# A change to a kernel

A Trainium2 kernel in raw Bass. Each change is traced through the code before it is run; then its result is given, and at the end why.

## The inputs

From the reference program:

~~~python
kernel_name = 'mk_perceiver_d2_seqx_r4_c3dc92'
~~~

The reference program's inputs, by name, type and shape:

~~~text
x: float32 [1, 128, 512]
ctx_2048: float32 [1, 12544, 512]
itok_BxS_0_1023: int32 [1, 128]
L0_xattn_W_kvc: float32 [512, 128]
L0_xattn_W_dq: float32 [512, 192]
L0_xattn_W_uq: float32 [192, 2048]
L0_xattn_W_qr: float32 [192, 1024]
L0_xattn_W_uk: float32 [128, 2048]
L0_xattn_W_kr: float32 [128, 64]
L0_xattn_W_uv: float32 [128, 2048]
L0_xattn_W_o: float32 [2048, 512]
L0_attn_proj_w: float32 [512, 512]
L0_attn_proj_b: float32 [512]
L0_attn_qkv_w: float32 [1536, 512]
L0_attn_qkv_b: float32 [1536]
L0_attn_attn_out_w: float32 [512, 512]
L0_attn_attn_out_b: float32 [512]
L0_attn_ln_g: float32 [512]
L0_attn_ln_b: float32 [512]
L0_attn_in_proj_w: float32 [2048, 512]
L0_attn_conv_w: float32 [1024, 4]
L0_attn_conv_b: float32 [1024]
L0_attn_x_proj_w: float32 [160, 1024]
L0_attn_dt_proj_w: float32 [1024, 128]
L0_attn_dt_proj_b: float32 [1024]
L0_attn_A_log: float32 [1024, 16]
L0_attn_D: float32 [1024]
L0_attn_out_proj_w: float32 [512, 1024]
L0_ffn_w1: float32 [1408, 512]
L0_ffn_w2: float32 [1408, 512]
L0_ffn_w3: float32 [512, 1408]
L1_xattn_wq: float32 [512, 512]
L1_xattn_bq: float32 [512]
L1_xattn_wkv: float32 [1024, 512]
L1_xattn_bkv: float32 [1024]
L1_xattn_wp: float32 [512, 512]
L1_xattn_bp: float32 [512]
L1_attn_wq_a: float32 [512, 384]
L1_attn_q_a_ln_w: float32 [384]
L1_attn_wq_b: float32 [384, 3072]
L1_attn_wkv_a: float32 [512, 192]
L1_attn_kv_a_ln_w: float32 [128]
L1_attn_wkv_b: float32 [128, 4096]
L1_attn_wo: float32 [2048, 512]
L1_ffn_router_w: float32 [32, 512]
L1_ffn_e_bias: float32 [32]
L1_ffn_W_gate: float32 [32, 512, 256]
L1_ffn_W_up: float32 [32, 512, 256]
L1_ffn_W_down: float32 [32, 256, 512]
L1_ffn_shared_gate: float32 [512, 512]
L1_ffn_shared_up: float32 [512, 512]
L1_ffn_shared_down: float32 [512, 512]
~~~

## The kernel

This version passes the check below. Parts that the changes do not touch are left out, as marked.

~~~python
from contextlib import ExitStack
import numpy as np
import concourse.bass as bass
from concourse import mybir
ALU = mybir.AluOpType
ACT = mybir.ActivationFunctionType
F32 = mybir.dt.float32
I32 = mybir.dt.int32
U32 = mybir.dt.uint32
F32R = mybir.dt.float32r
BF16 = mybir.dt.bfloat16
F16 = mybir.dt.float16
AX = mybir.AxisListType.X
P = 128
D = 512
KC = D // P
H = 16
LK = 12544
WIN = 9
TB = 8
NB = P // TB
WK = WIN * TB
# ... lines 23 to 26 left out
NS = 16
NE = 32
CAP = 5
# ... lines 30 to 51 left out
L1X_K = dict(h=(14336, 16384), l=(18432, 20480), qh=8192, ql=8704)
L1X_R = dict(kh=25344, kl=27392, vh=38528, vl=40576, ch=(29440, 31488), cl=(33536, 35584), mrow=24320, ones=24832,
# ... lines 54 to 66 stand in the diff
SLOTS = len(MOE_W["ring"])
GROUPS = 8
PER = 4
# ... lines 70 to 72 left out
        self.sem, self.names, self.n = sem, names, 0
        self.at = {name: i + 1 for i, name in enumerate(names)}
        assert len(self.at) == len(names)
    def done(self, name):
        assert self.names[self.n] == name, (self.names[self.n], name)
        self.n += 1
        return self.sem, 1
    def __getitem__(self, name):
        return self.sem, self.at[name]
PE_STEPS = [
    "xT0 q_latent0 q_nope0 q_rope0 q_abs0 g0 g1 g2 g3 g4 g5 g6 g7 g8 kc kr krT kb S0 PT0 oc oh0 y0",
# ... lines 84 to 106 stand in the diff
            return st.enter_context(nc.sbuf_tensor(name, shape, dt))
        def sem(name):
            return st.enter_context(nc.semaphore(name))
        big = sb("big", [P, BIG])
        base = nc.sbuf_base - 4 * BIG
        def half_tensor(name, off, *shape):
            return nc.alloc_sbuf_tensor_at(name, [P, *shape], F32R, offset=base + 4 * off)
# ... lines 114 to 123 left out
        key_l = [half_tensor(f"key_l_{k}", o, 4, KB) for k, o in enumerate(L1X_K["l"])]
        q_h = half_tensor("q_h", L1X_K["qh"], 4, P)
        q_l = half_tensor("q_l", L1X_K["ql"], 4, P)
# ... lines 127 to 132 stand in the diff
        cst = sb("cst", [P, 721])
        ones = sb("ones", [P, P])
        cols = sb("cols", [P, 204])
        sc = sb("sc", [P, 128])
        bn = sb("bn", [P, 6])
        var = sb("var", [P, 16])
        rstd = sb("rstd", [P, 16])
        mhalf = sb("mhalf", [P, 2])
        seg_i = sb("seg_i", [P, 1 + P], I32)
        idx = sb("idx", [P, WIN], U32)
        pk = st.enter_context(nc.psum_tensor("pk", [P, 8, 512], F32))
        ident = cst[:, 0:128]
        ropeT = cst[:, 128:256]
        before = cst[:, 256:384]
        causal = cst[:, 384:512]
        ropet = cst[:, 512:640]
        same = cst[:, 640:712]
        jrow = cst[:, 712:721]
        def R(off, *shape, rows=P):
            n = 1
            for s in shape:
                n *= s
            v = big[0:rows, off:off + n]
            if len(shape) == 1:
                return v
            names = "abcd"[:len(shape)]
            return v.rearrange(f"p ({' '.join(names)}) -> p {' '.join(names)}",
                               **dict(zip(names, shape)))
# ... lines 161 to 174 left out
        pe_s = Steps(sem("pe_steps"), PE_STEPS)
        act_s = Steps(sem("act_steps"), ACT_STEPS)
        dve_s = Steps(sem("dve_steps"), DVE_STEPS)
        dve_chain = sem("dve_chain")
        act_chain = sem("act_chain")
        var_ready = sem("var_ready")
        rstd_ready = sem("rstd_ready")
        consts_set = sem("consts_set")
        gathered = sem("gathered")
        gathered2 = sem("gathered2")
# ... lines 185 to 191 stand in the diff
        wv_split = sem("wv_split")
        wk_upper = sem("wk_upper_written")
# ... lines 194 to 249 left out
        def slot_gate_up(e):
            return R(MOE_W["ring"][e % SLOTS], KC, 512)
        def slot_down(e):
            return R(MOE_W["ring"][e % SLOTS] + GU, 2, 512)
        L = loads
        block = st.enter_context(nc.Block())
        @block.sync
        def _(sp):
            def load(dst, name, group):
                sp.dma_start(dst, A[name]).then_inc(L[group], 16)
# ... lines 260 to 320 left out
            sp.dma_start(R(w["rows"], 1024), A["rows4"].broadcast_to([P, 1024])).then_inc(L["l1x_wp"], 16)
# ... lines 322 to 355 left out
            sp.wait_ge(proj_done, PROJECTED)
            w = L1A_W
# ... lines 358 to 369 stand in the diff
                if b in (7, 9, 11, 13):
                    if b == 7:
                        sp.wait_ge(s_done, 4 * BLOCKS)
                        for odd in range(2):
                            sp.wait_ge(k_spilled[odd], 16 * ((BLOCKS + 1 - odd) // 2))
                            sp.wait_ge(v_spilled[odd], 16 * values_spilled_by(BLOCKS - 1 - (BLOCKS - 1 - odd) % 2))
# ... lines 376 to 416 stand in the diff
                    load_down(e)
            sp.wait_ge(*dve_s["x6"])
            sp.dma_start(out, xres[:, :]).then_inc(stored, 16)
            sp.wait_ge(stored, 16)
        @block.gpsimd
# ... lines 422 to 430 stand in the diff
            g2 = R(L0X_T["g2"], WIN, P)
# ... lines 432 to 469 left out
            for b in range(BLOCKS):
# ... lines 471 to 478 left out
                if b >= 1:
# ... lines 480 to 487 stand in the diff
            def turn(dst, src, n=P):
                return nc.tensor.transpose(dst, src, ident[0:n, 0:n])
            def turn_x(k, bank, src=xn, name=None):
                pe.wait_ge(*dve_s[f"xn{k}"])
                for c in range(KC):
                    m = turn(pk[:, bank, c * P:(c + 1) * P], src[:, c * P:(c + 1) * P])
                m.then_inc(*pe_s.done(f"xT{k}"))
            def project_T(bank, w, x, cols_, kcs, m0=0):
                for m_ in range(cols_):
                    for c in range(kcs):
                        m = mm(pk[:, bank + m_ // 4, (m_ % 4) * P:(m_ % 4 + 1) * P],
                               w[:, c, (m0 + m_) * P:(m0 + m_ + 1) * P], x[:, c, :],
                               start=(c == 0), stop=(c == kcs - 1))
                return m
            def project(bank, w, x, n, kcs, n0=0, start=True, stop=True):
                for c in range(kcs):
                    m = mm(pk[:, bank, 0:n], x[:, c, :], w[:, c, n0:n0 + n],
                           start=(start and c == 0), stop=(stop and c == kcs - 1),
                           skip_group_check=not (start and stop))
                return m
            def bank4(b, h, rows=P, n=P):
                return pk[0:rows, b + h // 4, (h % 4) * n:(h % 4 + 1) * n]
# ... lines 510 to 539 left out
            qc = R(w["dq"], 2, P, rows=96)
# ... lines 541 to 556 left out
            qn = R(t["qn"], H, P)
# ... lines 558 to 603 left out
            qa, qr, krT = R(t["qa"], NB, P), R(t["qr"], NB, P), R(t["krT"], WIN, P)
# ... lines 605 to 773 left out
            def scores(b, g):
# ... lines 775 to 780 left out
                for k, (q, x) in enumerate(((q_h, key_h), (q_l, key_h), (q_h, key_l))):
                    for j in range(4):
                        r = slice(32 * j, 32 * j + 32)
                        m = mm(pk[:, j, 0:n], q[r, g, :], x[b % 2][r, g, 0:n], start=(k == 0), stop=(k == 2),
                               skip_group_check=True)
                m.then_inc(s_done, 1)
            def turned_scores(T):
# ... lines 788 to 792 left out
                for j in range(4):
                    r = slice(32 * j, 32 * j + 32)
                    mm(pk[:, (4 * T + j) % 7, :], ones_r[r, :], neg_max_rows[r, :], start=True, stop=False,
                       skip_group_check=True)
# ... lines 797 to 802 left out
            def weigh(T):
# ... lines 804 to 807 left out
                for g in range(4):
                    for j in range(4):
                        h = 4 * g + j
                        m = mm(pk[32 * j:32 * j + 32, 7, g * P:(g + 1) * P], v_old[b % 2][:, kt, 32 * h:32 * h + 32],
                           p_T[T % 2][:, j, g * P:(g + 1) * P], start=(T == 0 and g == 0), stop=(T == NT - 1),
                           skip_group_check=True)
# ... lines 814 to 825 left out
            pe.wait_ge(*dve_s["xT4"])
            project_T(1, R(t["wqT"], KC, D), xT, 4, KC).then_inc(*pe_s.done("q4"))
            pe.wait_ge(*dve_s["q4"])
# ... lines 829 to 845 left out
            pe.wait_ge(*dve_s["xm4"])
# ... lines 847 to 849 left out
            m.then_inc(*pe_s.done("m4"))
            pe.wait_ge(*act_s["wpT4"])
            pe.wait_ge(*dve_s["m4"])
# ... lines 853 to 865 left out
            pe.wait_ge(*dve_s["o4"])
            for c in range(KC):
                m = turn(pk[:, 1, c * P:(c + 1) * P], xn[:, c * P:(c + 1) * P])
            m.then_inc(*pe_s.done("oT4"))
            pe.wait_ge(*dve_s["oT4"])
            project(2, R(w["wpT"], KC, D), xT, D, KC).then_inc(*pe_s.done("y4"))
            w, t = L1A_W, L1A_T
# ... lines 873 to 935 stand in the diff
                       R(t["g"], NE * CAP), start=True, stop=True)
            m.then_inc(*pe_s.done("xg6"))
            pe.wait_ge(*dve_s["gw6"])
# ... lines 939 to 960 stand in the diff
                pe.wait_ge(h_done, q + 1)
                for c in range(2):
                    m = turn(pk[:, 5, c * P:(c + 1) * P], hh[:, c, :])
                m.then_inc(hT_done, 1)
            def down(q):
                for j in range(PER):
                    e = PER * q + j
                    pe.wait_ge(down_in[e % SLOTS], 16 * (e // SLOTS + 1))
# ... lines 969 to 976 left out
            def combine(q):
                pe.wait_ge(y_copied, q + 1)
                mm(pk[:, 7, :], gwT[:, q, :], Y, start=False, stop=(q == GROUPS - 1),
# ... lines 980 to 991 stand in the diff
            def copy(dst, src):
                return nc.scalar.activation(dst, src, ACT.Copy)
            def two(name, off, bank, n=512, rows=P):
                act.wait_ge(*pe_s[name])
                return copy(R(off + 2 * n, 2, n, rows=rows), pk[0:rows, bank + 2:bank + 4, 0:n])
            t = L0X_T
            two("q_nope0", t["qn"], 2).then_inc(*act_s.done("qn0"))
            act.wait_ge(L["wv"], 16)
            copy(wv_h[:, :, :], R(FILL["raw_v"], KC, D)).then_inc(wv_upper, 1)
# ... lines 1001 to 1006 left out
            for j in (1, 3, 5, 7):
                act.wait_ge(*pe_s[f"g{j}"])
                copy(gT[:, j, :], pk[:, (6 + j) % 8, :]).then_inc(*act_s.done(f"g{j}"))
# ... lines 1010 to 1012 left out
            def fill_high(i):
                act.wait_ge(fill_loaded[i % 3], 16 * (i // 3 + 1))
                copy(fill_h[i % 3][:, :, :], fill_raw[i % 3]).then_inc(fill_upper, 1)
            def fill_take(i):
# ... lines 1017 to 1019 left out
                copy(fill_out[i % 3], pk[:, fill_bank(i), :]).then_inc(fill_copied, 1)
# ... lines 1021 to 1093 left out
            def decay(c, half):
                dA = R(t["dA"] + (c % 2) * 2048, NS, P)
                for s in range(8 * half, 8 * half + 8):
                    m = nc.scalar.activation(dA[:, s, :], dl[:, c, :], ACT.Exp,
                                             scale=cols[:, 76 + c * NS + s:77 + c * NS + s])
# ... lines 1099 to 1119 left out
            scale = float(32.0 ** -0.5)
            def ctx_high(b):
# ... lines 1122 to 1125 left out
                nc.scalar.activation(ctx_h[b % 2][:, 0:nt], ctx_raw[b % 2][:, 0:nt], ACT.Copy).then_inc(ctx_upper, 1)
            def take(b, what, g):
# ... lines 1128 to 1141 left out
                if what == "k":
                    act.wait_ge(proj_copied, i + 1)
                    copy(key_h[b % 2][:, g, 0:n], k_new[b % 2][:, g, 0:n]).then_inc(key_upper, 1)
            def weights(T):
# ... lines 1146 to 1150 left out
                nc.scalar.activation(p_T[T % 2][:, 0, :], pk[:, b0, :], ACT.Exp, scale=scale).then_inc(exp_done, 1)
# ... lines 1152 to 1160 left out
            act.wait_ge(*pe_s["wqT4"])
            copy(R(t["wqT"], 4, 512)[:, 2:4], pk[:, 2:4, :]).then_inc(*act_s.done("wqT4"))
# ... lines 1163 to 1169 left out
            copy(R(L1X_W["wpT"] + 1024, 2, 512), pk[:, 2:4, :]).then_inc(*act_s.done("wpT4"))
            for T in range(NT):
                weights(T)
# ... lines 1173 to 1202 stand in the diff
            for q in range(GROUPS):
                act.wait_ge(gu_done, q + 1)
                if q >= 1:
                    act.wait_ge(h_done, q)
                nc.scalar.activation(eg, pk[:, 3 + q % 2, 0:256], ACT.Silu).then_inc(eg_done, 1)
# ... lines 1208 to 1210 left out
                copy(hT, pk[:, 5, 0:256]).then_inc(hTc_done, 1)
        @block.vector
        def _(dve):
            V = nc.vector
            n_chain = [0]
            def link(ins):
                n_chain[0] += 1
                ins.then_inc(dve_chain, 1)
                dve.wait_ge(dve_chain, n_chain[0])
            def step(ins, name):
                ins.then_inc(*dve_s.done(name))
                dve.wait_ge(*dve_s[name])
            def two(name, off, bank, n=512, rows=P, key=None):
                dve.wait_ge(*pe_s[name])
                step(V.tensor_copy(R(off, 2, n, rows=rows), pk[0:rows, bank:bank + 2, 0:n]), key)
            def layernorm(n, src, dst, key):
# ... lines 1227 to 1229 left out
                V.tensor_scalar(var[:, n:n + 1], sc[:, k + 1:k + 2], 1e-5, None, ALU.add).then_inc(var_ready, 1)
                dve.wait_ge(rstd_ready, n + 1)
                ins = V.tensor_scalar(dst, src, sc[:, k:k + 1], rstd[:, n:n + 1], ALU.subtract, ALU.mult)
                step(ins, key) if key else link(ins)
            def copy_xT(k, bank):
                dve.wait_ge(*pe_s[f"xT{k}"])
                step(V.tensor_copy(xT[:, :, :].rearrange("p a b -> p (a b)"), pk[:, bank, :]), f"xT{k}")
            def bc(ap, *shape):
                return ap.broadcast_to(list(shape))
            w, t = L0X_W, L0X_T
            V.memset(ones[:, :], 1.0).then_inc(consts_set, 1)
# ... lines 1241 to 1261 left out
                m = V.tensor_copy(R(t["qa"], NB, H, TB)[:, :, 4 * b:4 * b + 4, :].rearrange("p b h t -> p h b t"),
                                  pk[:, 2 + b, :].rearrange("p (h b t) -> p h b t", h=4, b=NB))
# ... lines 1264 to 1323 left out
            def banks(b, n):
                return pk[:, b:b + n // 4, :].rearrange("p b (h t) -> p (b h) t", h=4)
# ... lines 1326 to 1352 left out
            step(V.tensor_copy(R(t["pT"], 2, 512), pk[:, 0:2, :]), "PT1")
# ... lines 1354 to 1412 left out
            for c in range(DC):
                dA, hs = R(t["dA"] + (c % 2) * 2048, NS, P), R(t["dB"][c % 3], NS, P)
# ... lines 1415 to 1465 left out
            dve.wait_ge(*pe_s["wqT4"])
# ... lines 1467 to 1470 left out
            dve.wait_ge(*pe_s["q4"])
# ... lines 1472 to 1476 left out
            step(V.tensor_tensor(q_l[:, :, :], qT, q_h[:, :, :].bitcast(F32), ALU.subtract), "q4s")
            for b in range(BLOCKS):
                for g in range(4):
                    dve.wait_ge(s_done, 4 * b + g + 1)
                    V.tensor_reduce(peak[:, b, 4 * g:4 * g + 4], pk[:, 0:4, 0:KEYS[b]], AX, ALU.max).then_inc(max_done, 1)
# ... lines 1482 to 1487 stand in the diff
            link(V.tensor_copy(neg_max_h[:, :], sc[:, 32:48]))
            link(V.tensor_tensor(sc[:, 48:64], sc[:, 32:48], neg_max_h[:, :].bitcast(F32), ALU.subtract))
            parts = xn[:, :].rearrange("p (g j r) -> p g j r", g=4, j=4)
            link(V.tensor_copy(parts[:, :, :, 0], sc[:, 32:48].rearrange("p (g j) -> p g j", g=4)))
            link(V.tensor_tensor(parts[:, :, :, 0], parts[:, :, :, 0], sc[:, 48:64].rearrange("p (g j) -> p g j", g=4), ALU.subtract))
            step(V.tensor_copy(parts[:, :, :, 1], sc[:, 48:64].rearrange("p (g j) -> p g j", g=4)), "xm4")
            dve.wait_ge(*pe_s["m4"])
            step(V.tensor_copy(neg_max_rows[:, :], pk[:, 4, :]), "m4")
# ... lines 1496 to 1506 left out
            heads = xn[:, :].rearrange("p (h d) -> p h d", h=H)
            link(V.tensor_tensor(heads, pk[:, 0, :].rearrange("p (h d) -> p h d", h=H), bc(sc[:, 16:32].unsqueeze(2), P, H, 32), ALU.mult))
            link(V.tensor_tensor(xn[:, :], xn[:, :], R(w["rows"], D), ALU.add))
            fake_quant([xn[:, :]], 32, "o4")
# ... lines 1511 to 1518 stand in the diff
            V.tensor_scalar(var[:, 5:6], sc[:, 9:10], 1e-5, None, ALU.add).then_inc(var_ready, 1)
# ... lines 1520 to 1564 stand in the diff
                link(V.tensor_reduce(sc[:, 32 + 8 * k:40 + 8 * k], p3[:, hs, :], AX, ALU.add))
# ... lines 1566 to 1575 stand in the diff
            V.tensor_scalar(var[:, 8:9], sc[:, 9:10], 1e-5, None, ALU.add).then_inc(var_ready, 1)
            dve.wait_ge(rstd_ready, 8)
            step(V.tensor_scalar(xn[:, :], xres[:, :], sc[:, 8:9], rstd[:, 8:9], ALU.subtract, ALU.mult), "xn6")
            copy_xT(6, 0)
            sm = t["sm"]
            score, selm, biased = R(sm, NE), R(sm + 64, NE), R(sm + 32, NE)
            msk8 = R(t["msk"], 8, 8)
            dve.wait_ge(*act_s["rt6"])
            dve.wait_ge(L["router"], 48)
            link(V.tensor_tensor(biased, score, R(w["eb"], NE), ALU.add))
# ... lines 1586 to 1615 left out
            step(V.tensor_tensor(selm, above, level, ALU.add), "sel6")
            wsel = R(sm + 256, NE)
            link(V.tensor_tensor(wsel, score, selm, ALU.mult))
            link(V.tensor_reduce(sc[:, 16:17], wsel, AX, ALU.add))
# ... lines 1620 to 1641 stand in the diff
            for q in range(GROUPS):
                dve.wait_ge(eg_done, q + 1)
# ... lines 1644 to 1649 stand in the diff
                V.tensor_copy(Y, pk[:, 6, :]).then_inc(y_copied, 1)
            dve.wait_ge(cb_done, GROUPS)
            step(V.tensor_tensor(xres[:, :], pk[:, 7, :], xres[:, :], ALU.add), "x6")
def _chunks(a, p=P):
    k, n = a.shape
    return np.ascontiguousarray(a.reshape(k // p, p, n).transpose(1, 0, 2)).reshape(p, -1)
def _swapped(a):
    return np.concatenate([a, a[..., 32:], a[..., :32]], axis=-1)
# ... lines 1658 to 1662 left out
def kernel(**inputs):
# ... lines 1664 to 1666 left out
    cc = np.concatenate
# ... lines 1668 to 1674 left out
    ropet = rope[:P]
# ... lines 1676 to 1681 stand in the diff
    a["qr"] = _chunks(_swapped(I[p + "qr"].reshape(192, H, 64)).reshape(192, -1), 96)
    a["uk"] = np.ascontiguousarray(I[p + "uk"].reshape(P, H, P).transpose(2, 1, 0)).reshape(P, -1)
# ... lines 1684 to 1709 left out
    a["rows4"] = cc([I[p + "bkv"][D:], I[p + "bp"]])[None]
    p = "L1_attn_"
# ... lines 1712 to 1718 stand in the diff
    a["kbv"] = np.ascontiguousarray(kb[:, :, P:]).reshape(P, -1)
    a["wo5"] = _chunks(I[p + "wo"])
# ... lines 1721 to 1739 left out
~~~

## The check

Each version is built for the chip and then run in the instruction-level simulator with its race detector on. The run must end, and the outputs must be finite and agree with the reference within bounds. A version can fail by a data race, a semaphore race, a deadlock, NaN or inf, wrong values, a read of memory that it has not written, or a refusal by the build. The simulator fills memory that was never written with NaN and refuses most reads of bytes that still belong to an earlier tile.

## Change 1, to the kernel above

~~~diff
--- before.py
+++ after.py
@@ -54,13 +54,13 @@
              mh=24960)
 FILL = dict(raw_v=40576, raw=(42624, 43136, 43648), h=(44160, 44672, 45184), l=(45696, 46208, 46720),
             out=(47232, 47744, 48256))
-L1A_W = dict(qbn=25344, qbp=31488, qa=37632, kva=39168, kbk=40192, kbv=44800, wo=0)
-L1A_T = dict(ql=23552, qlT=23936, ckv=24320, kT=24576, kpe=24832, sq=24960, qn=25344, kn=27392, p=29440,
-             qp=31488, v=33536, rows=47872)
-MOE_W = dict(su=31488, sg=44800, router=46848, eb=46976, sd=29440,
-             ring=(8192, 11264, 14336, 17408, 20480, 35584, 38656, 41728, 0, 3072))
-MOE_T = dict(xg=25344, big=33536, gw=33536, gwT=34560, sm=23552, g=23872, sgt=24032, eg=24544, hh=24800, hT=25056,
-             msk=47008, y=48096)
+L1A_W = dict(qbn=25344, qbp=31488, qa=34560, kva=36096, kbk=37120, kbv=39168, wo=0)
+L1A_T = dict(ql=23552, qlT=23936, ckv=24320, kT=24576, kpe=24960, kn=34560, mask=36608, qc=37120, qs=38144, qn=25344,
+             p=29440, v=27392, pT=25344, o=29440, rows=47872, ropes=48384, ident=48640)
+MOE_W = dict(su=39680, sg=37632, router=48384, eb=48512, sd=25344,
+             ring=(8192, 11264, 14336, 17408, 20480, 41728, 44800, 31488, 34560, 0, 3072, 28416, 38656))
+MOE_T = dict(xg=27392, big=48608, gw=6144, gwT=7168, sm=23552, g=23872, sgt=24032, eg=24544, hh=24800, hT=25056,
+             msk=48544, y=47872)
 BIG = 48768
 SLOT = 3072
 GU = 2048
@@ -84,23 +84,23 @@
     "xT1 h1 qk1 v1 gam0 S1 PT1 c1 ao1 gam1 xT2 u2 gam2 z2 dt2 bc2 dl2 B2 C2 ys0 ys1 ys2 ys3 ys4 ys5 ys6 ys7 y2",
     "xT3 x13 x23 y3",
     "wqT4 xT4 q4 wpT4 m4 oq4 den4 oT4 y4",
-    "xT5 ql5 ckv5 qlT5 kT5 qn5 qp5 kn5 S5 v5 PT5 o5 y5",
-    "xT6 rt6 sg6 su6 pos6 xg6 gt6 sd6"]
+    "xT5 ckv5 ql5 kT5 qlT5 kn5 qn5 qp5a qp5b S5a S5b v5 PT5a PT5b o5a o5b y5",
+    "xT6 rt6 sg6 pos6 xg6 gt6 su6 sd6"]
 ACT_STEPS = [
     "qn0 qa0 g1 g3 g5 g7 kb P0 PT0 oc oh0",
     "P1 wr0 wr1 z2 cs2 wt0 Bb2 y_exp2 eA2 wr2 dA0 dA1 dA2 dA3 dA4 dA5 dA6 dA7 wt1 wt2",
     "e3",
     "wqT4 wpT4 on4",
-    "qn5 kn5 v5 P5a P5b PT5 o5",
-    "xz6 rt6 sg6 gz6 xg6 gt6"]
+    "kn5 qn5 P5a P5b v5 PT5a o5a",
+    "z6 gz6 rt6 sg6 xg6 gt6"]
 DVE_STEPS = [
     "xn0 xT0 idx qc0 qn0 qr0 qa0 g0 g2 g4 g6 g8 kc kr krT kb sub0 P0 PT0 oc oh0 x1",
     "xn1 xT1 h1 wsum0 qk1 v1 gam0 sub1 P1 PT1 c1 wsum1 ao1 xn2 xT2 gam1 wsum2 wc0 gam2 u2 conv2 wc1 dtbc2 "
     "dlin2 sp2 Bb2 delta2 ud2 sc0 hc0 sc1 hc1 sc2 hc2 sc3 hc3 sc4 hc4 sc5 hc5 sc6 hc6 sc7 hc7 y2s y2 wc2 x2",
     "xn3 xT3 wq4 h3 x3",
-    "wqT4 xn4 xT4 q4 q4s wp4_0 wp4_1 wp4_2 wp4_3 xm4 m4 o4 oT4 x4",
-    "xn5 xT5 ql5 kpe5 kT5 qn5 qp5 kn5 sub5a sub5b v5 P5a P5b PT5 o5 x5",
-    "xn6 xT6 sel6 sg6 pick6 gw6 xg6 gt6 x6"]
+    "wqT4 xn4 xT4 q4 q4s wp4_0 wp4_1 wp4_2 wp4_3 xb4 xm4 m4 o4 oT4 x4",
+    "xn5 xT5 kpe5 kT5 ql5 qlT5 kn5 mask5 qn5 qp5a qp5b sub5a sub5b P5a P5b PT5b o5b x5",
+    "xn6 xT6 sel6 pick6 gw6 xg6 gt6 sg6 x6"]
 def build(nc, A, out):
     with ExitStack() as st:
         def sb(name, shape, dt=F32):
@@ -127,6 +127,8 @@
         neg_max_rows = half_tensor("neg_max_rows", r["mrow"], 512)
         ones_r = half_tensor("ones_r", r["ones"], P)
         neg_max_h = half_tensor("neg_max_h", r["mh"], H)
+        ident_r = half_tensor("ident_r", L1A_T["ident"], P)
+        mask_r = half_tensor("mask_r", L1A_T["mask"], 4, P)
         xres = sb("xres", [P, D])
         xn = sb("xn", [P, D])
         xT = sb("xT", [P, KC, P])
@@ -185,7 +187,7 @@
         loads = {n: sem("ld_" + n) for n in (
             "x cst seg l0x_a l0x_b l0x_c l0x_d l0x_o cols rows0 wv l0a_a l0a_b l0a_c l0a_d l0a_o w1 w2 w3 l1x_wq l1x_wp l1x_k "
             "ctx0 ctx1 l1a_q l1a_k l1a_o router shared shared_d").split()}
-        gate_up_in = [sem(f"ld_gate_up{s}") for s in range(SLOTS)]
+        gate_up_in = [[sem(f"ld_gate_up_{part}{s}") for s in range(SLOTS)] for part in "ab"]
         down_in = [sem(f"ld_down{s}") for s in range(SLOTS)]
         stored = sem("stored")
         wv_upper = sem("wv_upper_written")
@@ -358,12 +360,13 @@
             load(R(w["qa"], 1536), "qa5", "l1a_q")
             load(R(w["kva"], 1024), "kva", "l1a_q")
             load(R(w["qbn"], 6144), "qbn", "l1a_q")
-            load(R(w["qbp"], 6144), "qbp", "l1a_q")
+            load(R(w["qbp"], 3072), "qbp", "l1a_q")
             for b in range(2, BLOCKS):
                 fetch(b)
                 if b == 3:
                     sp.wait_ge(*dve_s["xm4"])
                     sp.dma_start(R(L1A_T["rows"], D), A["rows5"].broadcast_to([P, D])).then_inc(L["l1a_k"], 16)
+                    load(R(L1A_T["ropes"], 256), "ropes", "l1a_k")
                     load(R(w["kbk"], 2048), "kbk", "l1a_k")
                 if b == 5:
                     load(R(w["kbv"], 2048), "kbv", "l1a_k")
@@ -376,41 +379,45 @@
                     o = 2048 * ((b - 7) // 2)
                     sp.dma_start(R(w["wo"] + o, 2048), A["wo5"][:, o:o + 2048]).then_inc(L["l1a_o"], 16)
             moe = A["moe"]
-            def load_gate_up(e):
-                sp.dma_start(slot_gate_up(e), moe[e, :, 0:GU]).then_inc(gate_up_in[e % SLOTS], 16)
+            def load_gate_up(e, part):
+                cs = slice(2 * part, 2 * part + 2)
+                sp.dma_start(slot_gate_up(e)[:, cs, :], moe[e, :, 1024 * part:1024 * part + 1024].rearrange(
+                    "p (c n) -> p c n", c=2)).then_inc(gate_up_in[part][e % SLOTS], 16)
             def load_down(e):
                 sp.dma_start(slot_down(e), moe[e, :, GU:SLOT]).then_inc(down_in[e % SLOTS], 16)
+            def load_expert(e):
+                load_gate_up(e, 0)
+                load_gate_up(e, 1)
+                load_down(e)
             sp.wait_ge(*dve_s["x4"])
-            for e in range(5):
-                load_gate_up(e)
-                load_down(e)
-            sp.wait_ge(*pe_s["qp5"])
-            load_gate_up(5)
-            load_down(5)
+            for e in range(7):
+                load_expert(e)
+            sp.wait_ge(*pe_s["qp5b"])
+            load_expert(7)
             w = MOE_W
-            sp.wait_ge(*pe_s["kn5"])
-            for e in (6, 7):
-                load_gate_up(e)
-                load_down(e)
-            sp.wait_ge(*pe_s["S5"])
-            load(R(w["su"], 2048), "suw", "shared")
+            sp.wait_ge(*pe_s["S5b"])
+            load_expert(8)
             sp.wait_ge(*pe_s["v5"])
             load(R(w["router"], 128), "router", "router")
             sp.dma_start(R(w["eb"], NE), A["ebias"].broadcast_to([P, NE])).then_inc(L["router"], 16)
             sp.dma_start(R(MOE_T["msk"], 64), A["moec"].broadcast_to([P, 64])).then_inc(L["router"], 16)
             load(R(w["sg"], 2048), "sgw", "shared")
-            sp.wait_ge(*pe_s["PT5"])
+            load(R(w["su"], 2048), "suw", "shared")
+            sp.wait_ge(*pe_s["o5b"])
             load(R(w["sd"], 2048), "sdw", "shared_d")
             sp.wait_ge(*pe_s["y5"])
-            for e in (8, 9):
-                load_gate_up(e)
-                load_down(e)
+            for e in (9, 10, 11):
+                load_expert(e)
             for q in range(GROUPS):
                 freed = [e for e in range(PER * q + SLOTS, PER * q + SLOTS + PER) if e < NE]
                 if freed:
                     sp.wait_ge(gu_done, q + 1)
-                for e in freed:
-                    load_gate_up(e)
+                for part in range(2):
+                    for e in freed:
+                        load_gate_up(e, part)
+                if q == 0:
+                    sp.wait_ge(*pe_s["su6"])
+                    load_expert(12)
                 if freed:
                     sp.wait_ge(dn_done, q + 1)
                 for e in freed:
@@ -422,9 +429,9 @@
         def _(pool):
             nc.gpsimd.memset(mhalf[:, :], -0.5).then_inc(consts_set, 1)
             pool.wait_ge(consts_set, 2)
-            def inverse_root(n, c, k=1):
+            def inverse_root(n, c):
                 pool.wait_ge(var_ready, n + 1)
-                nc.gpsimd.tensor_tensor(rstd[:, c:c + k], var[:, c:c + k], mhalf[:, 0:k], ALU.pow).then_inc(rstd_ready, 1)
+                nc.gpsimd.tensor_tensor(rstd[:, c:c + 1], var[:, c:c + 1], mhalf[:, 0:1], ALU.pow).then_inc(rstd_ready, 1)
             inverse_root(0, 0)
             pool.wait_ge(*dve_s["idx"])
             g = R(L0X_T["g"], WIN, D)
@@ -480,8 +487,9 @@
                     key_low_parts(b - 1)
             key_low_parts(BLOCKS - 1)
             inverse_root(5, 5)
-            inverse_root(6, 6, 2)
-            inverse_root(7, 8)
+            inverse_root(6, 6)
+            inverse_root(7, 7)
+            inverse_root(8, 8)
         @block.tensor
         def _(pe):
             mm = nc.tensor.matmul
@@ -873,63 +881,88 @@
             turn_x(5, 0)
             pe.wait_ge(*dve_s["xT5"])
             pe.wait_ge(L["l1a_q"], 64)
+            project(2, R(w["kva"], KC, 256), xT, 256, KC).then_inc(*pe_s.done("ckv5"))
             project(1, R(w["qa"], KC, 384), xT, 384, KC).then_inc(*pe_s.done("ql5"))
-            project(2, R(w["kva"], KC, 256), xT, 256, KC).then_inc(*pe_s.done("ckv5"))
+            pe.wait_ge(*dve_s["kpe5"])
+            turn(pk[:, 3, 0:P], R(t["ckv"], P))
+            for c in range(2):
+                m = turn(pk[:, 3, (1 + c) * P:(2 + c) * P], R(t["kpe"], 2, P)[:, c, :])
+            m.then_inc(*pe_s.done("kT5"))
+            pe.wait_ge(L["l1a_k"], 64)
+            pe.wait_ge(*dve_s["kT5"])
+            ckT, qlT = R(t["kT"], 3, P), R(t["qlT"], 3, P)
+            kbk = R(w["kbk"], 1, 2048)
+            project_T(4, kbk, ckT, 8, 1)
             pe.wait_ge(*dve_s["ql5"])
-            ql = R(t["ql"], 3, P)
             for c in range(3):
-                m = turn(pk[:, 3, c * P:(c + 1) * P], ql[:, c, :])
+                m = turn(pk[:, 2, c * P:(c + 1) * P], R(t["ql"], 3, P)[:, c, :])
             m.then_inc(*pe_s.done("qlT5"))
-            pe.wait_ge(*dve_s["kpe5"])
-            turn(pk[:, 4, 0:P], R(t["ckv"], P))
-            turn(pk[:, 4, P:2 * P], R(t["kpe"], P)).then_inc(*pe_s.done("kT5"))
-            pe.wait_ge(*dve_s["kT5"])
-            qlT = R(t["qlT"], 3, P)
+            project_T(6, kbk, ckT, 8, 1, m0=8).then_inc(*pe_s.done("kn5"))
+            pe.wait_ge(*dve_s["qlT5"])
             project_T(0, R(w["qbn"], 3, 2048), qlT, H, 3).then_inc(*pe_s.done("qn5"))
-            project_T(4, R(w["qbp"], 3, 2048), qlT, H, 3).then_inc(*pe_s.done("qp5"))
+            pe.wait_ge(*dve_s["kn5"])
+            wqp = R(w["qbp"], 3, 1024)
+            project_T(4, wqp, qlT, 4, 3).then_inc(*pe_s.done("qp5a"))
+            project_T(5, wqp, qlT, 4, 3, m0=4).then_inc(*pe_s.done("qp5b"))
+            def place(h):
+                return 8 * (h // 8) + 4 * (h % 2) + (h % 8) // 2
+            qn, kn, qc5, qs5 = R(t["qn"], H, P), R(t["kn"], H, P), R(t["qc"], 8, P), R(t["qs"], 8, P)
             pe.wait_ge(*dve_s["qn5"])
             pe.wait_ge(*act_s["qn5"])
-            ckT = R(t["kT"], 2, P)
-            pe.wait_ge(L["l1a_k"], 48)
-            project_T(0, R(w["kbk"], 1, 2048), ckT, H, 1).then_inc(*pe_s.done("kn5"))
-            pe.wait_ge(*dve_s["kn5"])
             pe.wait_ge(*act_s["kn5"])
-            qn, qp, kn = R(t["qn"], H, P), R(t["qp"], H, P), R(t["kn"], H, P)
-            for h in range(H):
-                mm(bank4(0, h), qn[:, h, :], kn[:, h, :], start=True, stop=False)
-                m = mm(bank4(0, h), qp[:, h, :], ckT[:, 1, :], start=False, stop=True)
-            m.then_inc(*pe_s.done("S5"))
+            pe.wait_ge(*dve_s["mask5"])
+            for k, half in enumerate("ab"):
+                heads = range(8 * k, 8 * k + 8)
+                for b in range(2):
+                    if k:
+                        pe.wait_ge(*dve_s["qp5b"])
+                    mm(pk[:, 2 + 2 * k + b, :], ident_r[:, :], mask_r[:, :, :], start=True, stop=False, skip_group_check=True)
+                for h in heads:
+                    mm(bank4(2, place(h)), qn[:, h, :], kn[:, h, :], start=False, stop=False, skip_group_check=True)
+                pe.wait_ge(*dve_s["qp5" + half])
+                for q_part, c in ((qc5, 1), (qs5, 2)):
+                    for h in heads:
+                        r = slice(64 * (h % 2), 64 * (h % 2) + 64)
+                        m = mm(bank4(2, place(h)), q_part[r, h // 2, :], ckT[r, c, :], start=False, stop=(c == 2),
+                               skip_group_check=True)
+                m.then_inc(*pe_s.done("S5" + half))
             for b in range(4):
-                m = mm(pk[:, 4 + b, :], ckT[:, 0, :], R(w["kbv"], 2048)[:, b * 512:(b + 1) * 512], start=True, stop=True)
+                m = mm(pk[:, (6 + b) % 8, :], ckT[:, 0, :], R(w["kbv"], 2048)[:, b * 512:(b + 1) * 512], start=True, stop=True)
             m.then_inc(*pe_s.done("v5"))
-            pe.wait_ge(*dve_s["v5"])
+            pr = R(t["p"], H, P)
+            for k, half in enumerate("ab"):
+                pe.wait_ge(*dve_s["P5" + half])
+                for i in range(8 * k, 8 * k + 8):
+                    m = turn(bank4(2, i), pr[:, i, :])
+                m.then_inc(*pe_s.done("PT5" + half))
+            v, pT = R(t["v"], H, P), R(t["pT"], H, P)
             pe.wait_ge(*act_s["v5"])
-            pr = R(t["p"], H, P)
-            for h in range(H):
-                if h % 8 == 0:
-                    pe.wait_ge(*dve_s["P5a" if h == 0 else "P5b"])
-                m = turn(bank4(4, h), pr[:, h, :])
-            m.then_inc(*pe_s.done("PT5"))
-            pe.wait_ge(*dve_s["PT5"])
-            pe.wait_ge(*act_s["PT5"])
-            v, pT = R(t["v"], H, P), R(t["kn"], H, P)
-            for h in range(H):
-                m = mm(bank4(0, h), v[:, h, :], pT[:, h, :], start=True, stop=True)
-            m.then_inc(*pe_s.done("o5"))
-            pe.wait_ge(*dve_s["o5"])
-            pe.wait_ge(*act_s["o5"])
+            pe.wait_ge(*act_s["PT5a"])
+            by_place = sorted(range(H), key=place)
+            for i, h in enumerate(by_place):
+                if i == 8:
+                    pe.wait_ge(*dve_s["PT5b"])
+                m = mm(pk[:, (6 + i // 4) % 8, (i % 4) * P:(i % 4 + 1) * P], v[:, h, :], pT[:, i, :], start=True, stop=True)
+                if i % 8 == 7:
+                    m.then_inc(*pe_s.done("o5" + "ab"[i // 8]))
+            wo, o5 = R(w["wo"], H, D), R(t["o"], H, P)
+            pe.wait_ge(*act_s["o5a"])
             pe.wait_ge(L["l1a_o"], 64)
-            project(4, R(w["wo"], H, D), R(t["qn"], H, P), D, H).then_inc(*pe_s.done("y5"))
+            for i, h in enumerate(by_place):
+                if i == 8:
+                    pe.wait_ge(*dve_s["o5b"])
+                m = mm(pk[:, 2, :], o5[:, i, :], wo[:, h, :], start=(i == 0), stop=(i == H - 1))
+            m.then_inc(*pe_s.done("y5"))
             w, t = MOE_W, MOE_T
             turn_x(6, 0)
             pe.wait_ge(*dve_s["xT6"])
             pe.wait_ge(L["router"], 48)
             project(1, R(w["router"], KC, NE), xT, NE, KC).then_inc(*pe_s.done("rt6"))
             pe.wait_ge(L["shared"], 32)
-            project_T(3, R(w["sg"], KC, D), xT, 4, KC).then_inc(*pe_s.done("sg6"))
-            project_T(4, R(w["su"], KC, D), xT, 4, KC).then_inc(*pe_s.done("su6"))
+            project_T(2, R(w["sg"], KC, D), xT, 4, KC).then_inc(*pe_s.done("sg6"))
+            pe.wait_ge(*act_s["rt6"])
             pe.wait_ge(*dve_s["sel6"])
-            mm(pk[:, 2, 0:NE], before, R(t["sm"] + 64, NE), start=True, stop=True).then_inc(*pe_s.done("pos6"))
+            mm(pk[:, 1, NE:2 * NE], before, R(t["sm"] + 64, NE), start=True, stop=True).then_inc(*pe_s.done("pos6"))
             pe.wait_ge(*dve_s["pick6"])
             for c in range(KC):
                 m = mm(pk[:, 5 + c // 2, (c % 2) * NE * CAP:(c % 2 + 1) * NE * CAP], xn[:, c * P:(c + 1) * P],
@@ -939,22 +972,20 @@
             for q in range(GROUPS):
                 m = turn(pk[:, q // 4, (q % 4) * P:(q % 4 + 1) * P], R(t["gw"], GROUPS, P)[:, q, :])
             m.then_inc(*pe_s.done("gt6"))
-            pe.wait_ge(*dve_s["sg6"])
-            pe.wait_ge(L["shared_d"], 16)
-            project(7, R(w["sd"], KC, D), R(t["sgt"], KC, P), D, KC, stop=False).then_inc(*pe_s.done("sd6"))
-            xg = R(t["xg"], KC, NE, 32)
+            xg = R(t["xg"], KC, NE, CAP)
             gwT = R(t["gwT"], GROUPS, P)
             hh, hT, Y = R(t["hh"], 2, P), R(t["hT"], 2, P), R(t["y"], D)
             def gate_up(q):
-                for j in range(PER):
-                    e = PER * q + j
-                    pe.wait_ge(gate_up_in[e % SLOTS], 16 * (e // SLOTS + 1))
                 if q >= 2:
                     pe.wait_ge(h_done, q - 1)
                 for c in range(KC):
+                    if c % 2 == 0:
+                        for j in range(PER):
+                            e = PER * q + j
+                            pe.wait_ge(gate_up_in[c // 2][e % SLOTS], 16 * (e // SLOTS + 1))
                     for j in range(PER):
                         e = PER * q + j
-                        m = mm(pk[32 * j:32 * j + 32, 3 + q % 2, :], xg[:, c, e, :], slot_gate_up(e)[:, c, :],
+                        m = mm(pk[32 * j:32 * j + CAP, 3 + q % 2, :], xg[:, c, e, :], slot_gate_up(e)[:, c, :],
                                start=(c == 0), stop=(c == KC - 1), skip_group_check=True)
                 m.then_inc(gu_done, 1)
             def turn_h(q):
@@ -980,12 +1011,19 @@
                    skip_group_check=True).then_inc(cb_done, 1)
             pe.wait_ge(*dve_s["xg6"])
             pe.wait_ge(*act_s["xg6"])
-            pe.wait_ge(*dve_s["gt6"])
-            pe.wait_ge(*act_s["gt6"])
+            pe.wait_ge(*act_s["z6"])
             for q in range(GROUPS):
                 gate_up(q)
+                if q == 0:
+                    project_T(7, R(w["su"], KC, D), xT, 4, KC).then_inc(*pe_s.done("su6"))
                 turn_h(q)
                 down(q)
+                if q == 0:
+                    pe.wait_ge(*dve_s["sg6"])
+                    pe.wait_ge(L["shared_d"], 16)
+                    project(7, R(w["sd"], KC, D), R(t["sgt"], KC, P), D, KC, stop=False).then_inc(*pe_s.done("sd6"))
+                    pe.wait_ge(*dve_s["gt6"])
+                    pe.wait_ge(*act_s["gt6"])
                 combine(q)
         @block.scalar
         def _(act):
@@ -1173,30 +1211,32 @@
             act.wait_ge(pv_done, NT)
             copy(R(L1X_T["oT"], 512), pk[:, 7, :]).then_inc(*act_s.done("on4"))
             t = L1A_T
+            two("kn5", t["kn"], 4).then_inc(*act_s.done("kn5"))
             two("qn5", t["qn"], 0).then_inc(*act_s.done("qn5"))
-            two("kn5", t["kn"], 0).then_inc(*act_s.done("kn5"))
-            two("v5", t["v"], 4).then_inc(*act_s.done("v5"))
             for k, half in enumerate("ab"):
                 act.wait_ge(*dve_s["sub5" + half])
                 p5 = R(t["p"] + 1024 * k, 1024)
                 nc.scalar.activation(p5, p5, ACT.Exp, scale=float(192.0 ** -0.5)).then_inc(*act_s.done("P5" + half))
-            two("PT5", t["kn"], 4).then_inc(*act_s.done("PT5"))
-            two("o5", t["qn"], 0).then_inc(*act_s.done("o5"))
+            act.wait_ge(*pe_s["v5"])
+            copy(R(t["v"], 2, 512), pk[:, 6:8, :])
+            copy(R(t["v"] + 1024, 2, 512), pk[:, 0:2, :]).then_inc(*act_s.done("v5"))
+            act.wait_ge(*pe_s["PT5a"])
+            copy(R(t["pT"], 2, 512), pk[:, 2:4, :]).then_inc(*act_s.done("PT5a"))
+            act.wait_ge(*pe_s["o5a"])
+            copy(R(t["o"], 2, 512), pk[:, 6:8, :]).then_inc(*act_s.done("o5a"))
             t = MOE_T
+            act.wait_ge(*dve_s["PT5b"])
+            nc.scalar.activation(pk[:, 3:5, :], ones[:, 0:1].unsqueeze(2).broadcast_to([P, 2, 512]), ACT.Copy,
+                                 scale=0.0).then_inc(*act_s.done("z6"))
             act.wait_ge(*dve_s["x5"])
-            nc.scalar.activation(R(t["xg"], 4096), ones[:, 0:1].broadcast_to([P, 4096]), ACT.Copy,
-                                 scale=0.0).then_inc(*act_s.done("xz6"))
+            nc.scalar.activation(R(t["gw"], 1024), ones[:, 0:1].broadcast_to([P, 1024]), ACT.Copy,
+                                 scale=0.0).then_inc(*act_s.done("gz6"))
             act.wait_ge(*pe_s["rt6"])
             nc.scalar.activation(R(t["sm"], NE), pk[:, 1, 0:NE], ACT.Sigmoid).then_inc(*act_s.done("rt6"))
             act.wait_ge(*pe_s["sg6"])
-            nc.scalar.activation(R(t["sgt"], 512), pk[:, 3, :], ACT.Silu).then_inc(*act_s.done("sg6"))
-            act.wait_ge(*dve_s["sel6"])
-            nc.scalar.activation(R(t["gw"], 1024), ones[:, 0:1].broadcast_to([P, 1024]), ACT.Copy,
-                                 scale=0.0).then_inc(*act_s.done("gz6"))
+            nc.scalar.activation(R(t["sgt"], 512), pk[:, 2, :], ACT.Silu).then_inc(*act_s.done("sg6"))
             act.wait_ge(*pe_s["xg6"])
-            act.wait_ge(*act_s["xz6"])
-            copy(R(t["xg"], KC, NE, 32)[:, 2:4, :, 0:CAP],
-                 pk[:, 6, 0:2 * NE * CAP].rearrange("p (c e s) -> p c e s", c=2, e=NE)).then_inc(*act_s.done("xg6"))
+            copy(R(t["xg"] + 320, 320), pk[:, 6, 0:320]).then_inc(*act_s.done("xg6"))
             act.wait_ge(*pe_s["gt6"])
             copy(R(t["gwT"] + 512, 512), pk[:, 1, :]).then_inc(*act_s.done("gt6"))
             eg, hT = R(t["eg"], 256), R(t["hT"], 256)
@@ -1482,6 +1522,8 @@
                 if 2 <= b < 2 + KC:
                     dve.wait_ge(L["l1x_wp"], 32)
                     fake_quant([wp[:, b - 2, :]], 64, f"wp4_{b - 2}")
+                if b == 2 + KC:
+                    step(V.tensor_tensor(xres[:, :], xres[:, :], R(w["rows"] + D, D), ALU.add), "xb4")
             dve.wait_ge(max_done, 4 * BLOCKS)
             link(V.tensor_reduce(sc[:, 16:32], peak.rearrange("p b h -> p h b"), AX, ALU.max))
             link(V.tensor_scalar(sc[:, 32:48], sc[:, 16:32], -1.0, None, ALU.mult))
@@ -1511,8 +1553,7 @@
             dve.wait_ge(*pe_s["oT4"])
             step(V.tensor_copy(xT[:, :, :].rearrange("p a b -> p (a b)"), pk[:, 1, :]), "oT4")
             dve.wait_ge(*pe_s["y4"])
-            link(V.tensor_tensor(xres[:, :], pk[:, 2, :], xres[:, :], ALU.add))
-            step(V.tensor_tensor(xres[:, :], xres[:, :], R(w["rows"] + D, D), ALU.add), "x4")
+            step(V.tensor_tensor(xres[:, :], pk[:, 2, :], xres[:, :], ALU.add), "x4")
             w, t = L1A_W, L1A_T
             link(V.bn_stats(bn[:, :], xres[:, :]))
             link(V.bn_aggr(sc[:, 8:10], bn[:, :]))
@@ -1520,45 +1561,53 @@
             dve.wait_ge(rstd_ready, 6)
             step(V.tensor_scalar(xn[:, :], xres[:, :], sc[:, 8:9], rstd[:, 5:6], ALU.subtract, ALU.mult), "xn5")
             copy_xT(5, 0)
-            dve.wait_ge(L["l1a_k"], 48)
-            ql, ckv = R(t["ql"], 384), R(t["ckv"], 256)
+            dve.wait_ge(L["l1a_k"], 64)
+            ql, ckv = R(t["ql"], 384), R(t["ckv"], P)
+            k4 = R(t["kpe"], 2, 2, 64)
+            turned = xn[:, 0:P]
+            def mean_square(n, src, c, key=None):
+                link(V.bn_stats(bn[:, :], src))
+                link(V.bn_aggr(sc[:, c:c + 2], bn[:, :]))
+                link(V.scalar_tensor_tensor(out=sc[:, c + 2:c + 3], in0=sc[:, c:c + 1], scalar=sc[:, c:c + 1],
+                                            in1=sc[:, c + 1:c + 2], op0=ALU.mult, op1=ALU.add))
+                V.tensor_scalar(var[:, n:n + 1], sc[:, c + 2:c + 3], 1e-6, None, ALU.add).then_inc(var_ready, 1)
+            dve.wait_ge(*pe_s["ckv5"])
+            mean_square(6, pk[:, 2, 0:P], 8)
+            link(V.tensor_tensor(turned, pk[:, 2, P:2 * P], ropet, ALU.mult))
+            for i in range(2):
+                V.tensor_tensor(k4[:, 0, i, :], turned[:, 0:64], turned[:, 64:128], ALU.add)
+                V.tensor_tensor(k4[:, 1, i, 0:32], turned[:, 32:64], turned[:, 96:128], ALU.add)
+                m = V.tensor_tensor(k4[:, 1, i, 32:64], turned[:, 0:32], turned[:, 64:96], ALU.add)
+            link(m)
+            dve.wait_ge(rstd_ready, 7)
+            step(V.scalar_tensor_tensor(out=ckv, in0=pk[:, 2, 0:P], scalar=rstd[:, 6:7], in1=R(t["rows"] + 384, P),
+                                        op0=ALU.mult, op1=ALU.mult), "kpe5")
             dve.wait_ge(*pe_s["ql5"])
-            link(V.tensor_copy(ql, pk[:, 1, 0:384]))
-            dve.wait_ge(*pe_s["ckv5"])
-            link(V.tensor_copy(ckv, pk[:, 2, 0:256]))
-            scr = R(t["sq"], 384)
-            link(V.tensor_tensor(scr, ql, ql, ALU.mult))
-            link(V.tensor_reduce(sc[:, 12:13], scr, AX, ALU.add))
-            link(V.tensor_scalar(var[:, 6:7], sc[:, 12:13], 1.0 / 384, 1e-6, ALU.mult, ALU.add))
-            link(V.tensor_tensor(scr[:, 0:P], ckv[:, 0:P], ckv[:, 0:P], ALU.mult))
-            link(V.tensor_reduce(sc[:, 13:14], scr[:, 0:P], AX, ALU.add))
-            V.tensor_scalar(var[:, 7:8], sc[:, 13:14], 1.0 / 128, 1e-6, ALU.mult, ALU.add).then_inc(var_ready, 1)
-            dve.wait_ge(rstd_ready, 7)
-            step(V.scalar_tensor_tensor(out=ql, in0=ql, scalar=rstd[:, 6:7], in1=R(t["rows"], 384), op0=ALU.mult, op1=ALU.mult), "ql5")
-            link(V.scalar_tensor_tensor(out=ckv[:, 0:P], in0=ckv[:, 0:P], scalar=rstd[:, 7:8], in1=R(t["rows"] + 384, P), op0=ALU.mult, op1=ALU.mult))
-            link(V.tensor_tensor(ckv[:, P:2 * P], ckv[:, P:2 * P], ropet, ALU.mult))
-            c2 = R(t["ckv"] + P, 2, 64)
-            step(V.tensor_tensor(R(t["kpe"], 2, 64), bc(c2[:, 0:1, :], P, 2, 64), bc(c2[:, 1:2, :], P, 2, 64), ALU.add), "kpe5")
+            mean_square(7, pk[:, 1, 0:384], 11)
+            dve.wait_ge(*pe_s["kT5"])
+            step(V.tensor_copy(R(t["kT"], 384), pk[:, 3, 0:384]), "kT5")
+            dve.wait_ge(rstd_ready, 8)
+            step(V.scalar_tensor_tensor(out=ql, in0=pk[:, 1, 0:384], scalar=rstd[:, 7:8], in1=R(t["rows"], 384),
+                                        op0=ALU.mult, op1=ALU.mult), "ql5")
             dve.wait_ge(*pe_s["qlT5"])
-            link(V.tensor_copy(R(t["qlT"], 384), pk[:, 3, 0:384]))
-            dve.wait_ge(*pe_s["kT5"])
-            step(V.tensor_copy(R(t["kT"], 256), pk[:, 4, 0:256]), "kT5")
+            step(V.tensor_copy(R(t["qlT"], 384), pk[:, 2, 0:384]), "qlT5")
+            two("kn5", t["kn"], 4, key="kn5")
+            link(V.tensor_copy(ident_r[:, :], ident))
+            step(V.tensor_scalar(mask_r[:, :, :], bc(causal.unsqueeze(1), P, 4, P), -1.0, 1.0e30, ALU.add, ALU.mult), "mask5")
             two("qn5", t["qn"], 0, key="qn5")
-            dve.wait_ge(*pe_s["qp5"])
-            step(V.tensor_tensor(R(t["qp"], H, P), pk[:, 4:8, :].rearrange("p b (h t) -> p (b h) t", h=4),
-                                 bc(ropeT.unsqueeze(1), P, H, P), ALU.mult), "qp5")
-            two("kn5", t["kn"], 0, key="kn5")
-            link(V.tensor_scalar(xn[:, 0:P], causal, -1.0, 3.0e38, ALU.add, ALU.mult))
+            for k, half in enumerate("ab"):
+                dve.wait_ge(*pe_s["qp5" + half])
+                src = pk[:, 4 + k, :].rearrange("p (m t) -> p m t", m=4)
+                for part, c in (("qc", 0), ("qs", 1)):
+                    m = V.tensor_tensor(R(t[part] + 512 * k, 4, P), src, bc(R(t["ropes"] + P * c, P).unsqueeze(1), P, 4, P), ALU.mult)
+                step(m, "qp5" + half)
             p3 = R(t["p"], H, P)
-            dve.wait_ge(*pe_s["S5"])
-            sps = pk[:, 0:4, :].rearrange("p b (h t) -> p (b h) t", h=4)
-            link(V.tensor_tensor(p3, sps, bc(xn[:, 0:P].unsqueeze(1), P, H, P), ALU.add))
-            link(V.tensor_reduce(sc[:, 16:32], p3, AX, ALU.max))
             for k, half in enumerate("ab"):
                 hs = slice(8 * k, 8 * k + 8)
-                step(V.tensor_tensor(p3[:, hs, :], p3[:, hs, :], bc(sc[:, 16 + 8 * k:24 + 8 * k].unsqueeze(2), P, 8, P),
+                dve.wait_ge(*pe_s["S5" + half])
+                link(V.tensor_reduce(sc[:, 16 + 8 * k:24 + 8 * k], banks(2 + 2 * k, 8), AX, ALU.max))
+                step(V.tensor_tensor(p3[:, hs, :], banks(2 + 2 * k, 8), bc(sc[:, 16 + 8 * k:24 + 8 * k].unsqueeze(2), P, 8, P),
                                      ALU.subtract), "sub5" + half)
-            two("v5", t["v"], 4, key="v5")
             for k, half in enumerate("ab"):
                 hs = slice(8 * k, 8 * k + 8)
                 dve.wait_ge(*act_s["P5" + half])
@@ -1566,10 +1615,12 @@
                 link(V.reciprocal(sc[:, 48 + 8 * k:56 + 8 * k], sc[:, 32 + 8 * k:40 + 8 * k]))
                 step(V.tensor_tensor(p3[:, hs, :], p3[:, hs, :], bc(sc[:, 48 + 8 * k:56 + 8 * k].unsqueeze(2), P, 8, P),
                                      ALU.mult), "P5" + half)
-            two("PT5", t["kn"], 4, key="PT5")
-            two("o5", t["qn"], 0, key="o5")
+            dve.wait_ge(*pe_s["PT5b"])
+            step(V.tensor_copy(R(t["pT"] + 1024, 2, 512), pk[:, 4:6, :]), "PT5b")
+            dve.wait_ge(*pe_s["o5b"])
+            step(V.tensor_copy(R(t["o"] + 1024, 2, 512), pk[:, 0:2, :]), "o5b")
             dve.wait_ge(*pe_s["y5"])
-            step(V.tensor_tensor(xres[:, :], pk[:, 4, :], xres[:, :], ALU.add), "x5")
+            step(V.tensor_tensor(xres[:, :], pk[:, 2, :], xres[:, :], ALU.add), "x5")
             w, t = MOE_W, MOE_T
             link(V.bn_stats(bn[:, :], xres[:, :]))
             link(V.bn_aggr(sc[:, 8:10], bn[:, :]))
@@ -1620,22 +1671,16 @@
             link(V.tensor_scalar(sc[:, 16:17], sc[:, 16:17], 1e-20, None, ALU.add))
             link(V.reciprocal(sc[:, 17:18], sc[:, 16:17]))
             link(V.tensor_scalar(wsel, wsel, sc[:, 17:18], 2.5, ALU.mult, ALU.mult))
-            dve.wait_ge(*pe_s["su6"])
-            dve.wait_ge(*act_s["sg6"])
-            sgt = R(t["sgt"], 512)
-            step(V.tensor_tensor(sgt, pk[:, 4, :], sgt, ALU.mult), "sg6")
             dve.wait_ge(*pe_s["pos6"])
             G = R(t["g"], NE, CAP)
             for k in range(CAP):
-                m = V.scalar_tensor_tensor(out=G[:, :, k], in0=pk[:, 2, 0:NE], scalar=float(k), in1=selm,
+                m = V.scalar_tensor_tensor(out=G[:, :, k], in0=pk[:, 1, NE:2 * NE], scalar=float(k), in1=selm,
                                            op0=ALU.is_equal, op1=ALU.mult)
             step(m, "pick6")
             dve.wait_ge(*act_s["gz6"])
             step(V.tensor_tensor(R(t["gw"], NE, 32)[:, :, 0:CAP], G, bc(wsel.unsqueeze(2), P, NE, CAP), ALU.mult), "gw6")
             dve.wait_ge(*pe_s["xg6"])
-            dve.wait_ge(*act_s["xz6"])
-            step(V.tensor_copy(R(t["xg"], KC, NE, 32)[:, 0:2, :, 0:CAP],
-                               pk[:, 5, 0:2 * NE * CAP].rearrange("p (c e s) -> p c e s", c=2, e=NE)), "xg6")
+            step(V.tensor_copy(R(t["xg"], 320), pk[:, 5, 0:320]), "xg6")
             dve.wait_ge(*pe_s["gt6"])
             step(V.tensor_copy(R(t["gwT"], 512), pk[:, 0, :]), "gt6")
             eg, hh, Y = R(t["eg"], 256), R(t["hh"], 256), R(t["y"], D)
@@ -1644,6 +1689,11 @@
                 if q >= 1:
                     dve.wait_ge(hT_done, q)
                 V.tensor_tensor(hh, pk[:, 3 + q % 2, 256:512], eg, ALU.mult).then_inc(h_done, 1)
+                if q == 0:
+                    dve.wait_ge(*pe_s["su6"])
+                    dve.wait_ge(*act_s["sg6"])
+                    sgt = R(t["sgt"], 512)
+                    step(V.tensor_tensor(sgt, pk[:, 7, :], sgt, ALU.mult), "sg6")
                 dve.wait_ge(dn_done, q + 1)
                 if q >= 1:
                     dve.wait_ge(cb_done, q)
@@ -1676,6 +1726,8 @@
     same = (np.arange(P)[:, None] % TB == np.arange(WK)[None, :] % TB)
     a["cst"] = cc([np.eye(P), ropet.T, i < j, j <= i, ropet, same, np.tile(np.arange(WIN), (P, 1))], axis=1).astype(np.float32)
     a["ropek"] = rope
+    co, si = ropet[:, 0:32].T, ropet[:, 96:128].T
+    a["ropes"] = cc([np.tile(co, (4, 1)), np.tile(cc([si, -si]), (2, 1))], axis=1).astype(np.float32)
     p = "L0_xattn_W_"
     a["dq"] = _chunks(I[p + "dq"])
     a["uq"] = _chunks(I[p + "uq"], 96)
@@ -1712,7 +1764,7 @@
     a["qa5"] = _chunks(I[p + "wq_a"])
     qb = I[p + "wq_b"].reshape(384, H, 192)
     a["qbn"] = _chunks(np.ascontiguousarray(qb[:, :, :P]).reshape(384, -1))
-    a["qbp"] = _chunks(_swapped(qb[:, :, P:]).reshape(384, -1))
+    a["qbp"] = _chunks(np.ascontiguousarray(qb[:, :, P:]).reshape(384, -1))
     a["kva"] = _chunks(cc([I[p + "wkv_a"][:, :P], _swapped(I[p + "wkv_a"][:, P:])], axis=1))
     kb = I[p + "wkv_b"].reshape(P, H, 2 * P)
     a["kbk"] = np.ascontiguousarray(kb[:, :, :P]).reshape(P, -1)
~~~

### Trace

1. Hunks in order.
- Offsets: L1A_W, L1A_T and MOE_W move; the ring grows to 13 slots.
- Step lists: PE, ACT and DVE names are reordered.
- New half tensors `ident_r` and `mask_r`; gate_up semaphores split in two.
- SP: `qbp` halves, `ropes` is loaded, expert loads are re-timed.
- Pool: `inverse_root(6, 6, 2)` and `inverse_root(7, 8)` become three calls.
- PE: new order for attention (banks 0-7) and the MoE prologue.
- ACT: copies re-split, `z6` zeroes banks 3 and 4, compact `xg`.
- DVE: `xb4`, `mean_square`, per-half scores, `sg6` moved into the q loop.
- Host: `ropes` added, `qbp` unswapped.

2. Does the attention map fit? qbn 25344-31488, qbp 31488-34560, qa to 36096, kva to 37120, kbk to 39168, kbv to 41216. rows ends at 48384, ropes at 48640, ident at 48768 = BIG. kn (34560-36608) lies on qa and kva, both read by the time PE signals kn5. mask (36608-37120) lies on kva. qc and qs lie on kbk, and DVE waits qp5a first, which PE issues after kn5. qn lies on qbn and waits for qn5. These are ordered. Who owned 48384 and above during the context attention is left out; ropes waits for `xm4`.

3. Load counts. l1a_q has 4 loads = 64. l1a_k has rows5, ropes, kbk and kbv = 64, and both PE and DVE wait for 64. Consistent.

4. Is the split rope right? DVE makes chunk 0 = [kr, kr] and chunk 1 = [kr2, kr1, kr2, kr1]. qc = [q1 co, q2 co] and qs = [q1 si, -q2 si]. The sum is q1co·kr1 + q2co·kr2 + q1si·kr2 - q2si·kr1, the rotated product. Row slices 64*(h%2) match on q and k, and `h // 2` indexes the pair. `place` is a permutation: h=0,2,4,6 → 0..3, h=1,3,5,7 → 4..7. `by_place` undoes it for v and wo. The values hold.

5. PSUM in attention. ckv5 is in bank 2 and ql5 in bank 1; DVE reads of bank 2 end at kpe5, before qlT is turned into bank 2 (after ql5). qn5 fills 0-3 after qlT5, by when DVE has read 1, 2 and 3. qp5a and qp5b fill 4 and 5 after dve kn5. Half a uses banks 2-3 after act qn5; half b waits qp5b before banks 4-5. v5 goes to 6, 7, 0, 1, freed by act kn5 and dve qn5. The mask matmul opens each bank with start=True and all later ones use start=False, so the bits accumulate as the Trainium skill's PSUM page describes. No conflict.

6. The merged inverse root is next. `mean_square(6, ...)` writes var[:, 6:7] and increments var_ready; `mean_square(7, ...)` writes var 7. Pool: `pool.wait_ge(var_ready, n + 1)`, then rstd column c, then rstd_ready +1.
- Calls 0 to 5 leave rstd_ready = 6; DVE waits 6 for xn5.
- inverse_root(6, 6) makes 7; DVE waits 7 before kpe5.
- inverse_root(7, 7) makes 8; DVE waits 8 before ql5.
- inverse_root(8, 8) waits var_ready 9 and makes 9.

Which value does the MoE layernorm wait for? The printed lines, in no hunk, are `V.tensor_scalar(var[:, 8:9], ...).then_inc(var_ready, 1)`, `dve.wait_ge(rstd_ready, 8)`, then the step reading `rstd[:, 8:9]` for "xn6". Before the change call (6,6,2) gave 7 and (7,8) gave 8, so 8 was right. Now 8 was reached back at ql5, so the wait passes at once.

7. Does anything else order the two? Pool starts the pow for column 8 only when the var write has completed. DVE does not wait on that write or on Pool; its next instruction reads rstd[:, 8:9] straight away. The semaphores on each side carry nothing from that Pool instruction. So Pool's write and DVE's read of rstd column 8 are unordered, on every schedule. The column has no earlier writer, since calls 0-7 write columns 0-7, so an early read also brings in NaN through xn6. The conflict itself is an unordered write/read pair.

8. MoE memory. Slots 0-6 load after x4. Slot 7 (31488) waits qp5b. Slot 8 (34560-37632) waits S5b, after kn, mask and qc reads. sg at 37632 and su at 39680 wait v5. sd over pT waits o5b. Slots 9 and 10 over wo and slot 11 (28416-31488) over o wait y5. Slot 12 (38656-41728) over sg and su waits su6. gw and gwT (6144-8192) lie on wo, and gz6 follows x5. xg is 27392-28032, under slot 11's start. These close.

9. MoE PSUM. z6 writes banks 3-4 after dve PT5b; bank 3 was read by ACT for PT5a, PE waits act PT5a before it issues o5a, and ACT waits o5a before z6. gate_up then writes only 5 rows per quadrant, so the other rows stay zero. `pos6` shares bank 1 with the router, and PE waits act rt6. su6 uses bank 7 and DVE's sg6 read comes before sd6's start=True, which waits dve sg6. No cycle: DVE reaches su6 after h_done 1, and PE issues su6 before it needs hT.

10. Step order. DVE emits kpe5, kT5, ql5, qlT5, kn5, mask5, qn5, qp5a, qp5b, as listed. xb4 comes at b = 6, after wp4_3. PE emits gt6, su6, sd6. The assertion in `done` holds.

11. Weighing: the rest holds as far as printed. The certain fault is the stale threshold `dve.wait_ge(rstd_ready, 8)` against a ninth increment, leaving Pool's write of rstd[:, 8:9] unordered with DVE's read. A NaN or unwritten read is its consequence; the race detector should name the pair first. Forecast: data race.

Verdict before the run: it fails with a data race (chance of passing: 3 in 100).

### Result

The version read memory that it had not written, or went out of bounds.

~~~text
RuntimeError: Attempt to read data for sbuf tensor rstd (id: 41) accessed memory that's uninitialized
~~~

## Trying a fix

Steps 6 and 7 found it. The uninitialized `rstd` is column 8: `dve.wait_ge(rstd_ready, 8)` before "xn6" passes on call 7's increment, while `inverse_root(8, 8)` makes count 9. The message prints no column; its 41 is the tensor's id. The final wait must demand 9.

~~~diff
--- before.py
+++ after.py
@@ -1626,5 +1626,5 @@
             link(V.bn_aggr(sc[:, 8:10], bn[:, :]))
             V.tensor_scalar(var[:, 8:9], sc[:, 9:10], 1e-5, None, ALU.add).then_inc(var_ready, 1)
-            dve.wait_ge(rstd_ready, 8)
+            dve.wait_ge(rstd_ready, 9)
             step(V.tensor_scalar(xn[:, :], xres[:, :], sc[:, 8:9], rstd[:, 8:9], ALU.subtract, ALU.mult), "xn6")
             copy_xT(6, 0)
~~~

`rstd_ready` reaches 9 only when Pool's ninth power has written `rstd[:, 8:9]`, so the read for "xn6" is ordered after it. `var_ready` also reaches 9 in the MoE layernorm, so Pool's wait is met and no deadlock arises. The wait for 8 before "ql5" is right and stays. The remaining risk is a fault in the MoE part that this early read hid: compact `xg`, slot 12's load, bank 7 shared by su6 and sd6. Its printed orderings close. Chance of passing: 90 in 100.

The patched version passed the check.

The run confirms that waiting for the ninth `rstd_ready` increment is enough, and that no later fault in the MoE part stops the check; the patched version was not run on a chip. The patch cures the fault. It gives up no part of the change and adds only the order that the read of `rstd[:, 8:9]` needs. The printed waits for 6, 7 and 8 match their calls, so no other place needs mending. The pass does not prove each hunk on its own.

## Why change 1 failed

The deciding rule comes from the code: the threshold of a wait on a counting semaphore must be no lower than the count that the call producing the value brings it to. Before the change the merged call raised the count once for two columns, so the unchanged wait matched the last call. A chip would be harmed too (not run): the overview page of the Trainium skill says engines are ordered only through semaphores, so DVE could normalise with whatever the column held.

The trace in hindsight. The cause was found in step 6. Step 11 went wrong in the ranking: "the race detector should name the pair first". It assumed without checking that the unordered pair is reported before the bad read. Step 7 already held the facts against this: Pool may begin only after DVE's `var_ready` increment, DVE's next wait passes at once, and the printed code shows no earlier writer. With the pow still ahead, the read meets memory that was never written, and the stated check refuses such a read. That made an uninitialized read the better forecast.

Step 7's "calls 0-7 write columns 0-7" rests partly on calls that are left out: the printed ones show only columns 0, 5, 6, 7 and 8. Its claim that an early read "also brings in NaN through xn6" missed that the simulator stopped at the read itself.

To carry over. When one call that signals a counting semaphore is split in two, recount every later wait on that semaphore, including waits in unchanged lines. If the early read hits bytes with no previous writer, expect the uninitialized read to be reported rather than the race.
